# A change to a kernel

A Trainium2 kernel in raw Bass. Each change is traced through the code before it is run; then its result is given, and at the end why.

## The inputs

From the reference program:

~~~python
kernel_name = 'mk_adj_resnorm_d4_adj_r2_a528d3'
~~~

The reference program's inputs, by name, type and shape:

~~~text
x: float32 [4096, 128]
adj: float32 [4096, 4096]
L0_gnn_t: float32 [1]
L0_gnn_alpha: float32 [1]
L0_gnn_W: float32 [128, 128]
L0_gnn_b: float32 [128]
L1_gnn_kernel: float32 [128, 128]
L1_gnn_bias: float32 [128]
L2_gnn_t: float32 []
L2_gnn_alpha: float32 []
L2_gnn_beta: float32 []
L3_gnn_Wq: float32 [128, 128]
L3_gnn_bq: float32 [128]
L3_gnn_Wk: float32 [128, 128]
L3_gnn_bk: float32 [128]
L3_gnn_Wv: float32 [128, 128]
L3_gnn_bv: float32 [128]
L3_gnn_Ws: float32 [128, 128]
L3_gnn_bs: float32 [128]
L3_gnn_Wb: float32 [384, 1]
~~~

## The kernel

This version passes the check below. Parts that the changes do not touch are left out, as marked.

~~~python
from contextlib import ExitStack
import concourse.bass as bass
from concourse import mybir
F32 = mybir.dt.float32
F32R = mybir.dt.float32r
BF16 = mybir.dt.bfloat16
ALU = mybir.AluOpType
ACT = mybir.ActivationFunctionType
AX = mybir.AxisListType
P = 128
N = 4096
D = 128
NT = N // P
CW = 512
NC = N // CW
CT = CW // P
GROUPS = 4
GT = NT // GROUPS
HW = 256
HC = N // HW
HT = HW // P
QW = 1024
NQ = N // QW
HEADS, C = 4, 32
EPS = 1e-5
MASKED = -1.0e30
FLOOR = -1.0e29
def wait(eng, sem, value):
    if isinstance(value, int) and value <= 0:
        return
    eng.wait_ge(sem, value)
def apart(eng, passed):
    eng.sem_inc(passed, 1)
class Chain:
    def __init__(self, eng, sem, per):
        self.eng, self.sem, self.per = eng, sem, per
    def round(self, j):
        self.base, self.k = self.per * j, 0
    def add(self, ins):
        ins.then_inc(self.sem, 1)
        self.k += 1
    def sync(self):
        self.eng.wait_ge(self.sem, self.base + self.k)
    def link(self, ins):
        self.add(ins)
        self.sync()
    def done(self):
        assert self.k == self.per, (self.k, self.per)
def lagged(eng, n, lag, body):
    for j in range(2):
        body(j, j)
    with eng.Fori(1, n // 2) as t:
        for b in range(2):
            body(2 * t + b, b)
    for j in range(n, n + lag):
        body(j, j % 2)
def inside(j, n):
    return not isinstance(j, int) or 0 <= j < n
def graph_layers(nc, a):
    ctx = ExitStack()
    with ctx:
        def sem(name):
            return ctx.enter_context(nc.semaphore(name))
        def sb(name, shape, dt=F32, at=ctx):
            return at.enter_context(nc.sbuf_tensor(name, shape, dt))
        def ps(name, shape):
            return ctx.enter_context(nc.psum_tensor(name, shape, F32))
        pair = [ps(f"pair{k}", [P, QW]) for k in range(2)]
        turned = [ps(f"turned{k}", [P, CW]) for k in range(3)]
        sums = ps("sums", [P, CW])
        banks = [pair[0][:, 0:CW], pair[0][:, CW:QW], pair[1][:, 0:CW], pair[1][:, CW:QW]]
        xa = sb("xa", [P, N])
        xb = sb("xb", [P, N])
        ident = sb("ident", [P, P])
        stack = sb("stack", [P, C])
        ones = sb("ones", [P, 1])
        w0 = sb("w0", [D, D])
        w1 = sb("w1", [D, D])
        bias0 = sb("bias0", [P, D])
        bias1 = sb("bias1", [P, D])
        wq = sb("wq", [D, D])
        wk = sb("wk", [D, HEADS, 4, C])
        bq = sb("bq", [P, 1])
        bk = sb("bk", [P, HEADS])
        wv = sb("wv", [D, D])
        ws = sb("ws", [D, D])
        bias_v = sb("bias_v", [P, D])
        bias_s = sb("bias_s", [P, D])
        gate_w = sb("gate_w", [P, 3 * D])
# ... lines 90 to 92 left out
        alpha0, alpha2, beta2 = scal[:, 0:1], scal[:, 1:2], scal[:, 2:3]
        keep0, sig_e, sig_d, sig2, negsig2 = (scal[:, k:k + 1] for k in range(3, 8))
# ... lines 95 to 102 left out
        rest_dram = nc.dram_tensor("rest_dram", (2, HC, P, HW), F32, kind="Internal").ap()
        q_dram = nc.dram_tensor("q_dram", (2, HEADS * C, N), F32, kind="Internal").ap()
# ... lines 105 to 109 left out
        keep_xt = sb("keep_xt", [D, N], F32, l01)
        part = [sb(f"part{b}", [P, GROUPS, CW], F32, l01) for b in range(2)]
# ... lines 112 to 124 left out
        mix = [sb(f"mix{k}", [P, 2, HW], F32, l2) for k in range(4)]
        st_hi = [sb(f"st_hi{b}", [D, HW], F32R, l2) for b in range(2)]
        st_lo = [sb(f"st_lo{b}", [D, HW], F32R, l2) for b in range(2)]
        agg2 = sb("agg2", [D, HW], F32, l2)
        lin2 = sb("lin2", [P, HW], F32, l2)
# ... lines 130 to 164 left out
        dots = sb("dots", [P, 5, HT], F32, l3)
        l3.close()
        x_loaded = [sem(f"x_loaded{g}") for g in range(GROUPS)]
        consts_in = sem("consts_in")
        N_CONST = 22
        passed_dve, passed_pool, passed_sp = (sem(f"passed_{e}") for e in ("dve", "pool", "sp"))
        setup_dve = sem("setup_dve")
        setup_act = sem("setup_act")
        setup_pool = sem("setup_pool")
        keep_ready = sem("keep_ready")
        cols_in = [sem(f"cols_in{g}") for g in range(GROUPS)]
        agg_mm = [sem(f"agg_mm{l}") for l in range(2)]
        part_done = sem("part_done")
        agg_out = [sem(f"agg_out{l}") for l in range(2)]
        lin_mm = [sem(f"lin_mm{l}") for l in range(2)]
        lin_chain = [sem(f"lin_chain{l}") for l in range(2)]
        rstd_pool = [sem(f"rstd_pool{l}") for l in range(4)]
# ... lines 182 to 200 left out
        agg2_out = sem("agg2_out")
        nat2 = sem("nat2")
        fin2 = sem("fin2")
# ... lines 204 to 241 left out
        FIN2 = 7
        FIN3 = 8
        PPA, PPD = 5, 7
        PPM = 7
        UNITS = HT * NQ
        LAG2 = UNITS + 3
        STEPS = HEADS * HT
        QUADS = NT // 4
# ... lines 250 to 260 left out
        def tile(jj, s):
            return not isinstance(jj, int) or 0 <= STEPS * jj + s < STEPS * HC
        def order(jj, s, q):
            if s < 0:
                jj, s = jj - 1, s + STEPS
            who, k = take[s, q]
            return who, (n_act if who == "act" else n_dve) * jj + k
        def used(jj, s, q):
            if s < 0:
                jj, s = jj - 1, s + STEPS
            na = max(k for (t, r), (w, k) in take.items() if w == "act" and (t, r) <= (s, q))
            nd = [k for (t, r), (w, k) in take.items() if w == "dve" and (t, r) <= (s, q)]
            return n_act * jj + na + 1, n_dve * jj + (max(nd) + 1 if nd else 0)
        def projections_over(eng):
            for b in range(2):
                eng.wait_ge(q_saved[b], 16 * NC // 2)
                eng.wait_ge(skip_saved[b], 16 * 2 * NC // 2)
        def one(ap):
            return ap.rearrange("o p n -> (o p) n")
        block = ctx.enter_context(nc.Block())
        @block.sync
        def _(sp):
            def load(dst, src):
                sp.dma_start(dst, src).then_inc(consts_in, 16)
            def load_cols(j, g):
                src = a_cols[bass.ds(2 * j, 2), :, g * GT:(g + 1) * GT, :].rearrange("h p m n -> p h m n")
                sp.dma_start(cols[g][:, :, :, :], src).then_inc(cols_in[g], 16)
            for g in range(GROUPS):
                m = slice(g * GT * D, (g + 1) * GT * D)
                src = a["x"].rearrange("(t p) d -> p t d", p=P)[:, g * GT:(g + 1) * GT, :]
                sp.dma_start(xa[:, m].rearrange("p (t d) -> p t d", d=D), src).then_inc(x_loaded[g], 16)
                load_cols(0, g)
                if g == 0:
                    load(ident[:, :], a["ident"])
                    load(w0[:, :], a["w0_t"])
                    load(bias0[:, :], a["b0"].partition_broadcast(P))
                    for t, name in ((alpha0, "alpha0"), (alpha2, "alpha2"), (beta2, "beta2")):
                        load(t, a[name].partition_broadcast(P))
            load(keep_xt[:, :], a["x_t"])
            for t, name in ((stack, "stack"), (w1, "w1"), (wv, "wv"), (ws, "ws"), (wq, "wq"),
                            (bq, "bq"), (bk, "bk")):
                load(t[:, :], a[name])
            for h in range(HEADS):
                load(wk[:, h, :, :], a["wk"][:, C * h:C * h + C].rearrange("d (o c) -> d o c", o=1)
                     .broadcast_to([D, 4, C]))
            for t, name in ((bias1, "b1"), (bias_v, "bv"), (bias_s, "bs")):
                load(t[:, :], a[name].partition_broadcast(P))
            load(gate_w[:, :], a["wb"].partition_broadcast(P))
            for l in range(2):
                if l == 1:
                    for g in range(GROUPS):
                        sp.wait_ge(agg_mm[0], GROUPS * (NC - 1) + g + 1)
                        sp.wait_ge(part_done, GROUPS * (NC - 1) + g + 1)
                        load_cols(0, g)
                with sp.Fori(1, NC) as j:
                    for g in range(GROUPS):
                        sp.wait_ge(agg_mm[l], GROUPS * (j - 1) + g + 1)
                        if l == 0:
                            sp.wait_ge(part_done, GROUPS * (j - 1) + g + 1)
                        load_cols(j, g)
            def load_rows2(jj, i):
                src = one(a_rows[bass.ds(HT * jj + i, 1), :, :])
                sp.dma_start(rows2[i][:, :], src).then_inc(rows2_in[i], 16)
            def body2(jj, b):
                for u in range(UNITS):
                    if u == 0 and inside(jj, HC):
                        wait(sp, sc2_out, UNITS * jj)
                        load_rows2(jj, 1)
                    if u == NQ and inside(jj, HC) and not (isinstance(jj, int) and jj == HC - 1):
                        wait(sp, sc2_out, UNITS * jj + NQ)
                        load_rows2(jj + 1, 0)
                    if inside(jj - 1, HC):
                        n = UNITS * (jj - 1) + u
                        wait(sp, mix_done, 2 * (n - 3))
                        src = a_cols[bass.ds(jj - 1, 1), :, 4 * u:4 * u + 4, :].rearrange("o p m n -> (o p) m n")
                        sp.dma_start(cols2[u % 4][:, :, :], src).then_inc(cols2_in[u % 4], 16)
# ... lines 337 to 345 left out
            def load_q(jj, h):
                src = q_dram[:, C * h:C * h + C, bass.ds(HW * jj, HW)]
                for pair_ in range(2):
                    dst = qs[h][2 * C * pair_:2 * C * pair_ + 2 * C, :].bitcast(F32)
                    sp.dma_start(dst, src).then_inc(q_in[h], 16)
            def load_rows3(jj, n):
                i, k = n // NQ, n % NQ
                src = one(a_rows[bass.ds(HT * jj + i, 1), :, QW * k:QW * k + QW])
                sp.dma_start(rows3[k % 2][:, :], src).then_inc(rows3_in[k % 2], 16)
            def load_rest(jj):
                src = rest_dram[:, bass.ds(jj, 1), :, :].rearrange("w o p n -> (o p) w n")
                sp.dma_start(rest_in[:, :, :], src).then_inc(rest_loaded, 16)
# ... lines 358 to 372 left out
            def step3(jj):
                for h, quarters in enumerate(((0, 1, 2, 3), (4, 5), (6, 7), ())):
                    if not (isinstance(jj, int) and jj == HC - 1):
                        for n in quarters:
                            sp.wait_ge(mask_done, HT * NQ * (jj + 1) + n - 1)
                            load_rows3(jj + 1, n)
                        sp.wait_ge(sc3_mm, NQ * (STEPS * jj + HT * (h + 1)))
                        load_q(jj + 1, h)
                    if h == 1 and not (isinstance(jj, int) and jj == 0):
                        sp.wait_ge(diff_pool, 2 * jj)
                        apart(sp, passed_sp)
                        sp.wait_ge(dots_done, 4 * jj)
                        apart(sp, passed_sp)
                        load_rest(jj)
# ... lines 387 to 391 left out
        def _(pe):
            for l in range(2):
                x_in, w = (xa, w0) if l == 0 else (xb, w1)
                def body(j, b, l=l, x_in=x_in, w=w):
                    def aggregate(groups):
                        if not inside(j, NC):
                            return
                        for g in groups:
                            if g == 0:
                                wait(pe, agg_out[l], j - 1)
                            pe.wait_ge(cols_in[g], 16 * (j + 1 + NC * l))
                            if isinstance(j, int) and j == 0:
                                if l == 0:
                                    pe.wait_ge(x_loaded[g], 16)
                                else:
                                    pe.wait_ge(lin_chain[0], CHAIN01[0] * (g + 1) * GT // CT)
                            for m in range(GT):
                                t = g * GT + m
                                mm = pe.matmul(pair[b][:, 0:CW].rearrange("p (h n) -> p h n", h=2),
                                               x_in[:, t * D:(t + 1) * D], cols[g][:, :, m, :],
                                               start=(t == 0), stop=(t == NT - 1))
                            mm.then_inc(agg_mm[l], 1)
                    aggregate((0,))
                    if inside(j - 1, NC):
                        o = 1 - b
                        if isinstance(j, int) and j == 1 and l == 0:
                            pe.wait_ge(consts_in, 16 * N_CONST)
                            pe.wait_ge(setup_pool, 2)
                        pe.wait_ge(agg_out[l], j)
                        wait(pe, lin_chain[l], CHAIN01[l] * (j - 2))
                        for i in range(CT):
                            mm = pe.matmul(turned[o][:, i * P:(i + 1) * P], agg[o][:, i * P:(i + 1) * P], w[:, :],
                                           start=True, stop=True)
                        if l == 0:
                            pe.wait_ge(part_done, GROUPS * j)
                            if inside(j - 2, NC):
                                pe.wait_ge(lin_chain[0], CHAIN01[0] * (j - 2) + 2)
                            for i in range(CT):
                                for g in range(GROUPS):
                                    mm = pe.matmul(sums[:, i:i + 1], part[o][:, g, i * P:(i + 1) * P], ones[:, :],
                                                   start=(g == 0), stop=(g == GROUPS - 1))
                        mm.then_inc(lin_mm[l], 1)
                    aggregate(range(1, GROUPS))
                    if l == 1 and inside(j - 1, NC):
                        pe.wait_ge(xn_done, CT * j)
                        wait(pe, lo_done, j - 1)
                        for i in range(CT):
                            mm = pe.transpose(turned[2][:, i * P:(i + 1) * P], xn[:, i * P:(i + 1) * P], ident[:, :])
                        mm.then_inc(xn_turn, 1)
                lagged(pe, NC, 1, body)
            def turn(r, slot, v, s):
                wait(pe, mix_done, r - 1)
                for m in range(2):
                    t = 4 * v + 2 * s + m
                    for i in range(HT):
                        mm = pe.transpose(turned[slot][:, m * HW + i * P:m * HW + (i + 1) * P],
                                          prob[turn.b][i][:, t * P:(t + 1) * P], ident[:, :])
                mm.then_inc(turn2, 1)
            def mix_product(r, v, s):
                pe.wait_ge(mix_done, r + 1)
                for m in range(2):
                    t = 4 * v + 2 * s + m
                    mm = pe.matmul(sums[:, 0:HW], xa[:, t * D:(t + 1) * D], mix[(2 * v + s) % 4][:, m, :],
                                   start=(t == 0), stop=(t == NT - 1))
                mm.then_inc(mix_mm, 1)
            def body2(jj, b):
                for u in range(UNITS):
                    i, k = divmod(u, NQ)
                    tau = UNITS * jj + u
                    v = (u - LAG2) % UNITS
                    c = jj + (u - LAG2) // UNITS
                    r = 2 * (tau - LAG2)
                    def scores(half_):
                        if not inside(jj, HC):
                            return
                        if half_ == 0:
                            if u == 0:
                                pe.wait_ge(st_done, 2 * (jj + 1))
                            wait(pe, sc2_out, tau - 1)
                        m = slice(k * QW + half_ * CW, k * QW + (half_ + 1) * CW)
                        o = pair[k % 2][:, half_ * CW:(half_ + 1) * CW]
                        rows = slice(i * P, (i + 1) * P)
                        pe.matmul(o, st_hi[b][:, rows], xn_hi[:, m], start=True, stop=False)
                        pe.matmul(o, st_lo[b][:, rows], xn_hi[:, m], start=False, stop=False)
                        mm = pe.matmul(o, st_hi[b][:, rows], xn_lo[:, m], start=False, stop=True)
                        if half_ == 1:
                            mm.then_inc(sc2_mm, 1)
                    turn.b = (b + (u - LAG2) // UNITS) % 2
                    scores(0)
                    if inside(c, HC):
                        if v == 0:
                            pe.wait_ge(scaled2, HT * (c + 1))
                        turn(r, 0, v, 0)
                    if inside(c - (v == 0), HC):
                        mix_product(r - 1, (v - 1) % UNITS, 1)
                    scores(1)
                    if inside(c, HC):
                        turn(r + 1, 1, v, 1)
                        if v == 0:
                            wait(pe, agg2_out, c)
                        mix_product(r, v, 0)
                    if u == 5 and inside(jj - 2, HC):
                        pe.wait_ge(agg2_out, jj - 1)
                        wait(pe, fin2, FIN2 * (jj - 2))
                        for i2 in range(HT):
                            mm = pe.transpose(turned[2][:, i2 * P:(i2 + 1) * P], agg2[:, i2 * P:(i2 + 1) * P], ident[:, :])
                        mm.then_inc(nat2, 1)
            pe.wait_ge(lo_done, NC)
            pe.wait_ge(hi_done, NC)
# ... lines 501 to 566 left out
            def head_natural(jj, g):
                gg = HEADS * jj + g
                pe.wait_ge(headt_out, gg + 1)
                for i in range(HT):
                    mm = pe.matmul(sums[:, C * i:C * i + C], headt[:, i * P:(i + 1) * P], stack[:, :],
                                   start=True, stop=True)
                mm.then_inc(head_nat, 1)
            def step3(jj, s):
                h, i = divmod(s, HT)
                def scores(k):
                    if tile(jj, s):
                        scores3(jj, h, i, k)
                def turns(lag, quads):
                    if tile(jj, s - lag):
                        turns3(jj, s - lag, quads)
                def products(lag, quads):
                    if tile(jj, HT * (h - lag)):
                        values(jj, h - lag, quads)
                scores(0)
                turns(2, (3,))
                if i == 1:
                    products(1, (0, 1))
                turns(2, (4,))
                if i == 0:
                    products(2, (6,))
                turns(2, (5,))
                scores(1)
                if i == 0:
                    products(2, (7,))
                if i == 1:
                    products(1, (2,))
                turns(2, (6,))
                scores(2)
                if i == 1:
                    products(1, (3,))
                turns(2, (7,))
                turns(1, (0,))
                scores(3)
                turns(1, (2, 1))
                if i == 0 and tile(jj, HT * (h - 2)):
                    head_natural(jj, h - 2)
                if i == 1:
                    products(1, (4, 5))
# ... lines 610 to 617 left out
                step3(HC, s)
        @block.scalar
        def _(act):
            act.wait_ge(consts_in, 16 * N_CONST)
            act.activation(sig_e, alpha2, ACT.Exp, scale=-1.0).then_inc(setup_act, 1)
            def body1(j, b):
                if inside(j - 1, NC):
                    act.wait_ge(lin_chain[1], CHAIN01[1] * j)
                    wait(act, rn_pool, 2 * (j - 1))
                    for i in range(CT):
                        act.activation(sq[:, i * P:(i + 1) * P], xa[:, bass.ds(CW * (j - 1) + i * P, P)],
                                       ACT.Square, accum_out=ssq[:, 0, i:i + 1]).then_inc(sq_done, 1)
                if inside(j, NC):
                    act.wait_ge(agg_mm[1], GROUPS * (j + 1))
                    wait(act, lin_mm[1], j - 1)
                    act.copy(agg[b][:, :], pair[b][:, 0:CW]).then_inc(agg_out[1], 1)
                if inside(j - 1, NC):
                    act.wait_ge(xn_turn, j)
                    act.copy(xn_hi[:, bass.ds(CW * (j - 1), CW)], turned[2][:, :]).then_inc(hi_done, 1)
            lagged(act, NC, 1, body1)
            def exp_scale(jj, b, i):
                n = HT * jj + i
                act.wait_ge(max2, n + 1)
                act.activation(prob[b][i][:, :], prob[b][i][:, :], ACT.Exp, bias=negmax2[:, i:i + 1],
                               accum_out=den2[:, i:i + 1]).then_inc(exp2, 1)
                act.wait_ge(exp2, n + 1)
                act.wait_ge(nrm_chain, 3 * (n + 1))
                act.activation(prob[b][i][:, :], prob[b][i][:, :], ACT.Copy,
                               scale=nrm2[:, 2, i:i + 1]).then_inc(scaled2, 1)
            def body2(jj, b):
                if inside(jj - 1, HC):
                    exp_scale(jj - 1, 1 - b, 1)
                if inside(jj - 2, HC):
                    act.wait_ge(mix_mm, 2 * UNITS * (jj - 1))
                    wait(act, nat2, jj - 2)
                    act.copy(agg2[:, :], sums[:, 0:HW]).then_inc(agg2_out, 1)
                if inside(jj, HC):
                    exp_scale(jj, b, 0)
            lagged(act, HC, 2, body2)
            act.wait_ge(x3_done, HC)
            def project(j, b):
                if inside(j, NC):
                    wait(act, x3_turn, j - 1)
                    act.copy(x3c[b][:, :], xb[:, bass.ds(CW * j, CW)]).then_inc(x3c_done, 1)
                if inside(j, NC):
                    act.wait_ge(x3_turn, j + 1)
                    wait(act, pp_mm, PPM * (j - 1))
                    act.copy(x3t[b][:, :], sums[:, :]).then_inc(x3t_done, 1)
                if inside(j - 1, NC):
                    c = 1 - b
# ... lines 668 to 675 left out
            def exps(jj, s, half_):
                sg = STEPS * jj + s
                h, i = divmod(s % STEPS, HT)
                if half_ == 0:
                    act.wait_ge(max3, sg + 1)
                m = slice(half_ * N // 2, (half_ + 1) * N // 2)
                act.activation(score[s % 2][:, m], score[s % 2][:, m], ACT.Exp, bias=negmax3[:, s % 2:s % 2 + 1],
                               accum_out=den3[:, h, half_, i:i + 1]).then_inc(exp3, 1)
            def out_of_psum(jj, s, quads):
                for q in quads:
                    who, n = order(jj, s, q)
                    if who == "act":
                        act.wait_ge(turn_a, n + 1)
                        i = s % HT
                        act.copy(probt[:, 4 * q:4 * q + 4, i * P:(i + 1) * P],
                                 turned[take[s % STEPS, q][1] % 2][:, :].rearrange("p (m n) -> p m n", m=4))\
                            .then_inc(ev_a, 1)
            def step3(jj, s):
                h, i = divmod(s, HT)
                if tile(jj, s - 1):
                    exps(jj, s - 1, 0)
                if i == 0 and tile(jj, HT * (h - 2)):
                    gg = HEADS * jj + h - 2
                    act.wait_ge(pv_mm, gg + 1)
                    wait(act, head_nat, gg)
                    act.copy(headt[:, :], sums[:, 0:HW]).then_inc(headt_out, 1)
                if tile(jj, s - 2):
                    out_of_psum(jj, s - 2, range(4, QUADS))
                if tile(jj, s - 1):
                    exps(jj, s - 1, 1)
                    out_of_psum(jj, s - 1, range(4))
                if s == 4 and tile(jj, -1):
                    act.wait_ge(dots_done, 4 * jj)
                    act.activation(dots[:, 2, :], dots[:, 1, :], ACT.Exp, scale=-1.0).then_inc(gate_act, 1)
            for s in range(STEPS):
                if s == 1:
                    projections_over(act)
                step3(0, s)
            with act.Fori(1, HC) as jj:
                for s in range(STEPS):
# ... lines 716 to 719 left out
        def _(pool):
            pool.memset(ones[:, :], 1.0).then_inc(setup_pool, 1)
            pool.memset(half[:, :], -0.5).then_inc(setup_pool, 1)
            pool.wait_ge(setup_pool, 2)
            def inverse_root(out, tmp, in_, least, op, n, sem_, count):
                apart(pool, passed_pool)
                pool.tensor_scalar(tmp, in_, least, None, op).then_inc(sem_, 1)
                pool.wait_ge(sem_, count + 1)
                pool.tensor_tensor(out, tmp, half[:, 0:1].to_broadcast([P, n]), ALU.pow).then_inc(sem_, 1)
            for l in range(2):
                def body(j, b, l=l):
                    if inside(j - 1, NC):
                        pool.wait_ge(lin_chain[l], CHAIN01[l] * j - 4)
                        inverse_root(rstd[:, :], var_e[:, :], mv[:, :, 1], EPS, ALU.add, CT, rstd_pool[l], 2 * (j - 1))
                        if l == 1:
                            pool.wait_ge(sq_done, CT * j)
                            inverse_root(ssq[:, 2, :], ssq[:, 1, :], ssq[:, 0, :], 1e-16, ALU.max, CT, rn_pool, 2 * (j - 1))
                lagged(pool, NC, 1, body)
                if l == 0:
                    pool.wait_ge(lin_chain[0], CHAIN01[0] * NC)
                    inverse_root(dis[:, :], dis_t[:, :], rowsum[:, :], 1.0, ALU.max, NT, dis_done, 0)
            pool.wait_ge(lo_done, 1)
            pool.wait_ge(hi_done, 1)
            def body2(jj, b):
                if inside(jj, HC):
                    wait(pool, sc2_mm, UNITS * (jj - 1))
                    pool.tensor_copy(st_hi[b][:, :], xn_hi[:, bass.ds(HW * jj, HW)].bitcast(F32)).then_inc(st_done, 1)
                    pool.tensor_copy(st_lo[b][:, :], xn_lo[:, bass.ds(HW * jj, HW)].bitcast(F32)).then_inc(st_done, 1)
                if inside(jj - 2, HC):
                    pool.wait_ge(fin2, FIN2 * (jj - 1))
                    inverse_root(rstd[:, 0:HT], var_e[:, 0:HT], mv[:, 0:HT, 1], EPS, ALU.add, HT, rstd_pool[2], 2 * (jj - 2))
            lagged(pool, HC, 2, body2)
            def store(j, b):
                pool.wait_ge(pp_dve, PPD * j + 3)
                for c in range(2):
                    dst = one(rest_dram[0, bass.ds(2 * j + c, 1), :, :])
                    pool.dma_start(dst, skip_out[b][:, c * HW:(c + 1) * HW]).then_inc(skip_saved[b], 16)
                pool.dma_start(q_dram[:, :, bass.ds(CW * j, CW)].rearrange("w p n -> p w n"),
                               q_out[b][:, :, :].bitcast(F32)).then_inc(q_saved[b], 16)
# ... lines 759 to 766 left out
            def residual3(jj):
                pool.wait_ge(att_done, HEADS * HT * (jj + 1))
                pool.wait_ge(rest_loaded, 16 * (jj + 1))
                wait(pool, fin3, FIN3 * jj)
                pool.tensor_tensor(diff[:, :], skip_in, att[:, :], ALU.subtract).then_inc(diff_pool, 1)
                pool.tensor_tensor(base[:, :], att[:, :], x3_in, ALU.add).then_inc(diff_pool, 1)
# ... lines 773 to 784 left out
            def step3(jj, b):
                last = isinstance(jj, int) and jj >= HC - 1
                first = isinstance(jj, int) and jj == 0
                if not last:
                    masks3(jj + 1, 1 - b, range(0, 3))
                if not first:
                    residual3(jj - 1)
                if not last:
                    masks3(jj + 1, 1 - b, range(3, 6))
                if not first:
                    finish3(jj - 1)
                if not last:
                    masks3(jj + 1, 1 - b, range(6, HT * NQ))
# ... lines 798 to 809 left out
            pool.wait_ge(stored, 16 * HC)
        @block.vector
        def _(dve):
            def setup():
                dve.wait_ge(consts_in, 16 * N_CONST)
                for g in range(GROUPS):
                    dve.wait_ge(x_loaded[g], 16)
                dve.tensor_scalar(keep0, alpha0, -1.0, 1.0, ALU.mult, ALU.add).then_inc(setup_dve, 1)
                dve.wait_ge(setup_dve, 1)
                dve.tensor_scalar(keep_xt[:, :], keep_xt[:, :], keep0, None, ALU.mult).then_inc(setup_dve, 1)
                dve.tensor_tensor(gate_out[:, :], gate_w[:, 0:D], gate_w[:, 2 * D:3 * D], ALU.add).then_inc(setup_dve, 1)
                dve.tensor_tensor(gate_skip[:, :], gate_w[:, D:2 * D], gate_w[:, 2 * D:3 * D], ALU.subtract).then_inc(setup_dve, 1)
                dve.wait_ge(setup_act, 1)
                dve.tensor_scalar(sig_d, sig_e, 1.0, None, ALU.add).then_inc(setup_dve, 1)
                dve.wait_ge(setup_dve, 5)
                dve.reciprocal(sig2, sig_d).then_inc(setup_dve, 1)
                dve.wait_ge(setup_dve, 6)
                dve.tensor_scalar(negsig2, sig2, -1.0, None, ALU.mult).then_inc(setup_dve, 1)
                dve.wait_ge(setup_dve, 7)
            for l in range(2):
                x_res, x_out = (xa, xb) if l == 0 else (xb, xa)
                chain = Chain(dve, lin_chain[l], CHAIN01[l])
                def body(j, b, l=l, x_res=x_res, x_out=x_out, chain=chain):
                    def row_sums(groups):
                        if l == 0 and inside(j, NC):
                            for g in groups:
                                if g == 0:
                                    wait(dve, lin_mm[0], j - 1)
                                dve.wait_ge(cols_in[g], 16 * (j + 1))
                                dve.tensor_reduce(part[b][:, g, :].rearrange("p (h n) -> p h n", h=2),
                                                  cols[g][:, :, :, :].rearrange("p h m n -> p h n m"),
                                                  AX.X, ALU.add).then_inc(part_done, 1)
                    row_sums(range(2))
                    if inside(j - 1, NC):
# ... lines 844 to 877 left out
                        if l == 1:
# ... lines 879 to 881 left out
                            for i in range(CT):
                                dve.tensor_scalar(xn[:, i * P:(i + 1) * P], xa[:, bass.ds(CW * (j - 1) + i * P, P)],
                                                  ssq[:, 2, i:i + 1], None, ALU.mult).then_inc(xn_done, 1)
                    row_sums(range(2, GROUPS))
                    if l == 0 and isinstance(j, int) and j == 0:
                        setup()
                    if l == 0 and inside(j, NC):
                        dve.wait_ge(agg_mm[0], GROUPS * (j + 1))
                        dve.scalar_tensor_tensor(agg[b][:, :], pair[b][:, 0:CW], alpha0,
                                                 keep_xt[:, bass.ds(CW * j, CW)], ALU.mult, ALU.add)\
                            .then_inc(agg_out[0], 1)
# ... lines 893 to 919 left out
            def body2(jj, b):
                for u in range(UNITS):
                    i, k = divmod(u, NQ)
                    tau = UNITS * jj + u
                    v = (u - LAG2) % UNITS
                    c = jj + (u - LAG2) // UNITS
                    r = 2 * (tau - LAG2)
                    if inside(c, HC):
                        mix_tiles(r, 0, v, 0, c)
                    if u == 1 and inside(jj - 1, HC):
                        norm2(jj - 1, 1)
                    if u == 5 and inside(jj, HC):
                        norm2(jj, 0)
                    if inside(jj, HC):
                        dve.wait_ge(sc2_mm, tau + 1)
                        if k == 0:
                            dve.wait_ge(rows2_in[i], 16 * (jj + 1))
                        wait(dve, turn2, 2 * UNITS * (jj - 2) + 4 * k + 4)
                        apart(dve, passed_dve)
                        m = slice(k * QW, (k + 1) * QW)
                        dve.tensor_tensor_reduce(prob[b][i][:, m], pair[k % 2][:, :], rows2[i][:, m], beta2, -3.0e38,
                                                 ALU.mult, ALU.max, qmax2[:, i, k:k + 1]).then_inc(sc2_out, 1)
                        if k == NQ - 1:
                            dve.wait_ge(sc2_out, tau + 1)
                            dve.tensor_reduce(negmax2[:, i:i + 1], qmax2[:, i, :], AX.X, ALU.max, negate=True)\
                                .then_inc(max2, 1)
                    if inside(c, HC):
                        mix_tiles(r + 1, 1, v, 1, c)
                    if u == 6 and inside(jj - 2, HC):
                        fin.round(jj - 2)
                        dve.wait_ge(nat2, jj - 1)
                        for i2 in range(HT):
                            fin.add(dve.tensor_scalar(lin2[:, i2 * P:(i2 + 1) * P], turned[2][:, i2 * P:(i2 + 1) * P],
                                                      dis[:, bass.ds(HT * (jj - 2) + i2, 1)], None, ALU.mult))
                        fin.sync()
                        fin.link(dve.scalar_tensor_tensor(res2[:, :], xa[:, bass.ds(HW * (jj - 2), HW)], negsig2,
                                                          lin2[:, :], ALU.mult, ALU.add))
                        for i2 in range(HT):
                            fin.add(dve.bn_stats(stats[:, i2, :], res2[:, i2 * P:(i2 + 1) * P]))
                        fin.sync()
                        apart(dve, passed_dve)
                        for i2 in range(HT):
                            fin.add(dve.bn_aggr(mv[:, i2, :], stats[:, i2, :]))
                        fin.done()
                    if u == 7 and inside(jj - 2, HC):
                        dve.wait_ge(fin2, FIN2 * (jj - 1))
                        dve.wait_ge(rstd_pool[2], 2 * (jj - 1))
                        for i2 in range(HT):
                            ins = dve.tensor_scalar(xb[:, bass.ds(HW * (jj - 2) + i2 * P, P)],
                                                    res2[:, i2 * P:(i2 + 1) * P], mv[:, i2, 0:1], rstd[:, i2:i2 + 1],
                                                    ALU.subtract, ALU.mult)
                        ins.then_inc(x3_done, 1)
# ... lines 972 to 1009 left out
            def out_of_psum(jj, s, q):
                if (s % STEPS, q) in take and take[s % STEPS, q][0] == "dve":
                    _, n = order(jj, s, q)
                    i = s % HT
                    dve.wait_ge(turn_d, n + 1)
                    dve.tensor_copy(probt[:, 4 * q:4 * q + 4, i * P:(i + 1) * P],
                                    turned[2][:, :].rearrange("p (m n) -> p m n", m=4)).then_inc(ev_d, 1)
            def step3(jj, b, s):
                h, i = divmod(s, HT)
                live = tile(jj, s)
                def out(lag, q):
                    if tile(jj, s - lag):
                        out_of_psum(jj, s - lag, q)
                group = i == 0 and tile(jj, HT * (h - 2))
                gg, hd = HEADS * jj + h - 2, (h - 2) % HEADS
# ... lines 1025 to 1082 left out
                    fin.done()
            for jj in range(2):
                for s in range(STEPS):
                    if (jj, s) == (0, 1):
                        projections_over(dve)
                    step3(jj, jj, s)
            with dve.Fori(1, HC // 2) as t:
                for b in range(2):
# ... lines 1091 to 1095 left out
_OUT = (N, D)
def kernel(**inputs):
# ... lines 1098 to 1102 left out
    arrays = {
# ... lines 1104 to 1111 left out
        "bq": f["L3_gnn_bq"].reshape(P, 1), "bk": np.tile(f["L3_gnn_bk"].reshape(HEADS, C).T, (4, 1)),
# ... lines 1113 to 1117 left out
        "stack": np.tile(np.eye(C, dtype=np.float32), (4, 1)),
# ... lines 1119 to 1121 left out
    args = {k: nc.dram_tensor(f"in_{k}", v.shape, mybir.dt.from_np(v.dtype), kind="ExternalInput").ap()
            for k, v in arrays.items()}
    args["out"] = nc.dram_tensor("out_x", _OUT, F32, kind="ExternalOutput").ap()
# ... lines 1125 to 1128 left out
~~~

## The check

Each version is built for the chip and then run in the instruction-level simulator with its race detector on. The run must end, and the outputs must be finite and agree with the reference within bounds. A version can fail by a data race, a semaphore race, a deadlock, NaN or inf, wrong values, a read of memory that it has not written, or a refusal by the build. The simulator fills memory that was never written with NaN and refuses most reads of bytes that still belong to an earlier tile.

## Change 1, to the kernel above

~~~diff
--- before.py
+++ after.py
@@ -68,6 +68,7 @@
         pair = [ps(f"pair{k}", [P, QW]) for k in range(2)]
         turned = [ps(f"turned{k}", [P, CW]) for k in range(3)]
         sums = ps("sums", [P, CW])
+        mix_sums = [sums, turned[2]]
         banks = [pair[0][:, 0:CW], pair[0][:, CW:QW], pair[1][:, 0:CW], pair[1][:, CW:QW]]
         xa = sb("xa", [P, N])
         xb = sb("xb", [P, N])
@@ -165,8 +166,11 @@
         dots = sb("dots", [P, 5, HT], F32, l3)
         l3.close()
         x_loaded = [sem(f"x_loaded{g}") for g in range(GROUPS)]
-        consts_in = sem("consts_in")
-        N_CONST = 22
+        early_in = sem("early_in")
+        N_EARLY = 4
+        late_in = sem("late_in")
+        N_LATE = 17
+        keep_in = sem("keep_in")
         passed_dve, passed_pool, passed_sp = (sem(f"passed_{e}") for e in ("dve", "pool", "sp"))
         setup_dve = sem("setup_dve")
         setup_act = sem("setup_act")
@@ -175,6 +179,7 @@
         cols_in = [sem(f"cols_in{g}") for g in range(GROUPS)]
         agg_mm = [sem(f"agg_mm{l}") for l in range(2)]
         part_done = sem("part_done")
+        part_added = sem("part_added")
         agg_out = [sem(f"agg_out{l}") for l in range(2)]
         lin_mm = [sem(f"lin_mm{l}") for l in range(2)]
         lin_chain = [sem(f"lin_chain{l}") for l in range(2)]
@@ -280,39 +285,46 @@
         block = ctx.enter_context(nc.Block())
         @block.sync
         def _(sp):
-            def load(dst, src):
-                sp.dma_start(dst, src).then_inc(consts_in, 16)
+            def load_early(dst, src):
+                sp.dma_start(dst, src).then_inc(early_in, 16)
+            def load_late(dst, src):
+                sp.dma_start(dst, src).then_inc(late_in, 16)
             def load_cols(j, g):
                 src = a_cols[bass.ds(2 * j, 2), :, g * GT:(g + 1) * GT, :].rearrange("h p m n -> p h m n")
                 sp.dma_start(cols[g][:, :, :, :], src).then_inc(cols_in[g], 16)
+            def load_keep(j):
+                m = bass.ds(CW * j, CW)
+                sp.dma_start(keep_xt[:, m], a["x_t"][:, m]).then_inc(keep_in, 16)
+            load_early(alpha0, a["alpha0"].partition_broadcast(P))
             for g in range(GROUPS):
                 m = slice(g * GT * D, (g + 1) * GT * D)
                 src = a["x"].rearrange("(t p) d -> p t d", p=P)[:, g * GT:(g + 1) * GT, :]
                 sp.dma_start(xa[:, m].rearrange("p (t d) -> p t d", d=D), src).then_inc(x_loaded[g], 16)
                 load_cols(0, g)
-                if g == 0:
-                    load(ident[:, :], a["ident"])
-                    load(w0[:, :], a["w0_t"])
-                    load(bias0[:, :], a["b0"].partition_broadcast(P))
-                    for t, name in ((alpha0, "alpha0"), (alpha2, "alpha2"), (beta2, "beta2")):
-                        load(t, a[name].partition_broadcast(P))
-            load(keep_xt[:, :], a["x_t"])
-            for t, name in ((stack, "stack"), (w1, "w1"), (wv, "wv"), (ws, "ws"), (wq, "wq"),
-                            (bq, "bq"), (bk, "bk")):
-                load(t[:, :], a[name])
-            for h in range(HEADS):
-                load(wk[:, h, :, :], a["wk"][:, C * h:C * h + C].rearrange("d (o c) -> d o c", o=1)
-                     .broadcast_to([D, 4, C]))
-            for t, name in ((bias1, "b1"), (bias_v, "bv"), (bias_s, "bs")):
-                load(t[:, :], a[name].partition_broadcast(P))
-            load(gate_w[:, :], a["wb"].partition_broadcast(P))
+            load_keep(0)
+            load_early(ident[:, :], a["ident"])
+            load_early(w0[:, :], a["w0_t"])
+            load_early(bias0[:, :], a["b0"].partition_broadcast(P))
             for l in range(2):
                 if l == 1:
+                    for t, name in ((stack, "stack"), (w1, "w1"), (wv, "wv"), (ws, "ws"), (wq, "wq"),
+                                    (bq, "bq"), (bk, "bk")):
+                        load_late(t[:, :], a[name])
+                    for h in range(HEADS):
+                        load_late(wk[:, h, :, :], a["wk"][:, C * h:C * h + C].rearrange("d (o c) -> d o c", o=1)
+                                  .broadcast_to([D, 4, C]))
+                    for t, name in ((bias1, "b1"), (bias_v, "bv"), (bias_s, "bs")):
+                        load_late(t[:, :], a[name].partition_broadcast(P))
+                    load_late(gate_w[:, :], a["wb"].partition_broadcast(P))
+                    for t, name in ((alpha2, "alpha2"), (beta2, "beta2")):
+                        load_late(t, a[name].partition_broadcast(P))
                     for g in range(GROUPS):
                         sp.wait_ge(agg_mm[0], GROUPS * (NC - 1) + g + 1)
                         sp.wait_ge(part_done, GROUPS * (NC - 1) + g + 1)
                         load_cols(0, g)
                 with sp.Fori(1, NC) as j:
+                    if l == 0:
+                        load_keep(j)
                     for g in range(GROUPS):
                         sp.wait_ge(agg_mm[l], GROUPS * (j - 1) + g + 1)
                         if l == 0:
@@ -414,22 +426,24 @@
                     aggregate((0,))
                     if inside(j - 1, NC):
                         o = 1 - b
-                        if isinstance(j, int) and j == 1 and l == 0:
-                            pe.wait_ge(consts_in, 16 * N_CONST)
-                            pe.wait_ge(setup_pool, 2)
+                        if isinstance(j, int) and j == 1:
+                            if l == 0:
+                                pe.wait_ge(early_in, 16 * N_EARLY)
+                                pe.wait_ge(setup_pool, 2)
+                            else:
+                                pe.wait_ge(late_in, 16 * N_LATE)
                         pe.wait_ge(agg_out[l], j)
                         wait(pe, lin_chain[l], CHAIN01[l] * (j - 2))
                         for i in range(CT):
                             mm = pe.matmul(turned[o][:, i * P:(i + 1) * P], agg[o][:, i * P:(i + 1) * P], w[:, :],
                                            start=True, stop=True)
                         if l == 0:
-                            pe.wait_ge(part_done, GROUPS * j)
+                            pe.wait_ge(part_added, (GROUPS - 1) * j)
                             if inside(j - 2, NC):
                                 pe.wait_ge(lin_chain[0], CHAIN01[0] * (j - 2) + 2)
                             for i in range(CT):
-                                for g in range(GROUPS):
-                                    mm = pe.matmul(sums[:, i:i + 1], part[o][:, g, i * P:(i + 1) * P], ones[:, :],
-                                                   start=(g == 0), stop=(g == GROUPS - 1))
+                                mm = pe.matmul(sums[:, i:i + 1], part[o][:, 0, i * P:(i + 1) * P], ones[:, :],
+                                               start=True, stop=True)
                         mm.then_inc(lin_mm[l], 1)
                     aggregate(range(1, GROUPS))
                     if l == 1 and inside(j - 1, NC):
@@ -447,11 +461,11 @@
                         mm = pe.transpose(turned[slot][:, m * HW + i * P:m * HW + (i + 1) * P],
                                           prob[turn.b][i][:, t * P:(t + 1) * P], ident[:, :])
                 mm.then_inc(turn2, 1)
-            def mix_product(r, v, s):
+            def mix_product(r, v, s, b):
                 pe.wait_ge(mix_done, r + 1)
                 for m in range(2):
                     t = 4 * v + 2 * s + m
-                    mm = pe.matmul(sums[:, 0:HW], xa[:, t * D:(t + 1) * D], mix[(2 * v + s) % 4][:, m, :],
+                    mm = pe.matmul(mix_sums[b][:, 0:HW], xa[:, t * D:(t + 1) * D], mix[(2 * v + s) % 4][:, m, :],
                                    start=(t == 0), stop=(t == NT - 1))
                 mm.then_inc(mix_mm, 1)
             def body2(jj, b):
@@ -482,19 +496,20 @@
                         if v == 0:
                             pe.wait_ge(scaled2, HT * (c + 1))
                         turn(r, 0, v, 0)
-                    if inside(c - (v == 0), HC):
-                        mix_product(r - 1, (v - 1) % UNITS, 1)
+                    before = inside(c - (v == 0), HC)
+                    if before:
+                        if v == 1:
+                            wait(pe, fin2, FIN2 * (c - 1))
+                        mix_product(r - 2, (v - 1) % UNITS, 0, (turn.b + (v == 0)) % 2)
                     scores(1)
                     if inside(c, HC):
                         turn(r + 1, 1, v, 1)
-                        if v == 0:
-                            wait(pe, agg2_out, c)
-                        mix_product(r, v, 0)
+                    if before:
+                        mix_product(r - 1, (v - 1) % UNITS, 1, (turn.b + (v == 0)) % 2)
                     if u == 5 and inside(jj - 2, HC):
                         pe.wait_ge(agg2_out, jj - 1)
-                        wait(pe, fin2, FIN2 * (jj - 2))
                         for i2 in range(HT):
-                            mm = pe.transpose(turned[2][:, i2 * P:(i2 + 1) * P], agg2[:, i2 * P:(i2 + 1) * P], ident[:, :])
+                            mm = pe.transpose(mix_sums[b][:, i2 * P:(i2 + 1) * P], agg2[:, i2 * P:(i2 + 1) * P], ident[:, :])
                         mm.then_inc(nat2, 1)
             pe.wait_ge(lo_done, NC)
             pe.wait_ge(hi_done, NC)
@@ -618,7 +633,14 @@
                 step3(HC, s)
         @block.scalar
         def _(act):
-            act.wait_ge(consts_in, 16 * N_CONST)
+            def body0(j, b):
+                act.wait_ge(keep_in, 16 * (j + 1))
+                if isinstance(j, int) and j == 0:
+                    act.wait_ge(setup_dve, 1)
+                m = bass.ds(CW * j, CW)
+                act.activation(keep_xt[:, m], keep_xt[:, m], ACT.Copy, scale=keep0).then_inc(keep_ready, 1)
+            lagged(act, NC, 0, body0)
+            act.wait_ge(late_in, 16 * N_LATE)
             act.activation(sig_e, alpha2, ACT.Exp, scale=-1.0).then_inc(setup_act, 1)
             def body1(j, b):
                 if inside(j - 1, NC):
@@ -650,7 +672,7 @@
                 if inside(jj - 2, HC):
                     act.wait_ge(mix_mm, 2 * UNITS * (jj - 1))
                     wait(act, nat2, jj - 2)
-                    act.copy(agg2[:, :], sums[:, 0:HW]).then_inc(agg2_out, 1)
+                    act.copy(agg2[:, :], mix_sums[b][:, 0:HW]).then_inc(agg2_out, 1)
                 if inside(jj, HC):
                     exp_scale(jj, b, 0)
             lagged(act, HC, 2, body2)
@@ -703,13 +725,13 @@
                     out_of_psum(jj, s - 2, range(4, QUADS))
                 if tile(jj, s - 1):
                     exps(jj, s - 1, 1)
+                    if isinstance(jj, int) and (jj, s) == (0, 1):
+                        projections_over(act)
                     out_of_psum(jj, s - 1, range(4))
                 if s == 4 and tile(jj, -1):
                     act.wait_ge(dots_done, 4 * jj)
                     act.activation(dots[:, 2, :], dots[:, 1, :], ACT.Exp, scale=-1.0).then_inc(gate_act, 1)
             for s in range(STEPS):
-                if s == 1:
-                    projections_over(act)
                 step3(0, s)
             with act.Fori(1, HC) as jj:
                 for s in range(STEPS):
@@ -728,12 +750,22 @@
                 pool.tensor_tensor(out, tmp, half[:, 0:1].to_broadcast([P, n]), ALU.pow).then_inc(sem_, 1)
             for l in range(2):
                 def body(j, b, l=l):
+                    def add_sums(groups):
+                        if l == 0 and inside(j, NC):
+                            for g in groups:
+                                pool.wait_ge(part_done, GROUPS * j + g + 1)
+                                if g > 1:
+                                    pool.wait_ge(part_added, (GROUPS - 1) * j + g - 1)
+                                pool.tensor_tensor(part[b][:, 0, :], part[b][:, 0, :], part[b][:, g, :], ALU.add)\
+                                    .then_inc(part_added, 1)
+                    add_sums((1,))
                     if inside(j - 1, NC):
                         pool.wait_ge(lin_chain[l], CHAIN01[l] * j - 4)
                         inverse_root(rstd[:, :], var_e[:, :], mv[:, :, 1], EPS, ALU.add, CT, rstd_pool[l], 2 * (j - 1))
                         if l == 1:
                             pool.wait_ge(sq_done, CT * j)
                             inverse_root(ssq[:, 2, :], ssq[:, 1, :], ssq[:, 0, :], 1e-16, ALU.max, CT, rn_pool, 2 * (j - 1))
+                    add_sums((2, 3))
                 lagged(pool, NC, 1, body)
                 if l == 0:
                     pool.wait_ge(lin_chain[0], CHAIN01[0] * NC)
@@ -810,22 +842,19 @@
             pool.wait_ge(stored, 16 * HC)
         @block.vector
         def _(dve):
+            dve.wait_ge(early_in, 16)
+            dve.tensor_scalar(keep0, alpha0, -1.0, 1.0, ALU.mult, ALU.add).then_inc(setup_dve, 1)
             def setup():
-                dve.wait_ge(consts_in, 16 * N_CONST)
-                for g in range(GROUPS):
-                    dve.wait_ge(x_loaded[g], 16)
-                dve.tensor_scalar(keep0, alpha0, -1.0, 1.0, ALU.mult, ALU.add).then_inc(setup_dve, 1)
-                dve.wait_ge(setup_dve, 1)
-                dve.tensor_scalar(keep_xt[:, :], keep_xt[:, :], keep0, None, ALU.mult).then_inc(setup_dve, 1)
+                dve.wait_ge(late_in, 16 * N_LATE)
                 dve.tensor_tensor(gate_out[:, :], gate_w[:, 0:D], gate_w[:, 2 * D:3 * D], ALU.add).then_inc(setup_dve, 1)
                 dve.tensor_tensor(gate_skip[:, :], gate_w[:, D:2 * D], gate_w[:, 2 * D:3 * D], ALU.subtract).then_inc(setup_dve, 1)
                 dve.wait_ge(setup_act, 1)
                 dve.tensor_scalar(sig_d, sig_e, 1.0, None, ALU.add).then_inc(setup_dve, 1)
+                dve.wait_ge(setup_dve, 4)
+                dve.reciprocal(sig2, sig_d).then_inc(setup_dve, 1)
                 dve.wait_ge(setup_dve, 5)
-                dve.reciprocal(sig2, sig_d).then_inc(setup_dve, 1)
+                dve.tensor_scalar(negsig2, sig2, -1.0, None, ALU.mult).then_inc(setup_dve, 1)
                 dve.wait_ge(setup_dve, 6)
-                dve.tensor_scalar(negsig2, sig2, -1.0, None, ALU.mult).then_inc(setup_dve, 1)
-                dve.wait_ge(setup_dve, 7)
             for l in range(2):
                 x_res, x_out = (xa, xb) if l == 0 else (xb, xa)
                 chain = Chain(dve, lin_chain[l], CHAIN01[l])
@@ -883,9 +912,16 @@
                                 dve.tensor_scalar(xn[:, i * P:(i + 1) * P], xa[:, bass.ds(CW * (j - 1) + i * P, P)],
                                                   ssq[:, 2, i:i + 1], None, ALU.mult).then_inc(xn_done, 1)
                     row_sums(range(2, GROUPS))
-                    if l == 0 and isinstance(j, int) and j == 0:
-                        setup()
+                    if isinstance(j, int) and j == 0:
+                        if l == 0:
+                            dve.wait_ge(setup_dve, 1)
+                            dve.wait_ge(early_in, 16 * N_EARLY)
+                            for g in range(GROUPS):
+                                dve.wait_ge(x_loaded[g], 16)
+                        else:
+                            setup()
                     if l == 0 and inside(j, NC):
+                        dve.wait_ge(keep_ready, j + 1)
                         dve.wait_ge(agg_mm[0], GROUPS * (j + 1))
                         dve.scalar_tensor_tensor(agg[b][:, :], pair[b][:, 0:CW], alpha0,
                                                  keep_xt[:, bass.ds(CW * j, CW)], ALU.mult, ALU.add)\
@@ -949,7 +985,7 @@
                         fin.round(jj - 2)
                         dve.wait_ge(nat2, jj - 1)
                         for i2 in range(HT):
-                            fin.add(dve.tensor_scalar(lin2[:, i2 * P:(i2 + 1) * P], turned[2][:, i2 * P:(i2 + 1) * P],
+                            fin.add(dve.tensor_scalar(lin2[:, i2 * P:(i2 + 1) * P], mix_sums[b][:, i2 * P:(i2 + 1) * P],
                                                       dis[:, bass.ds(HT * (jj - 2) + i2, 1)], None, ALU.mult))
                         fin.sync()
                         fin.link(dve.scalar_tensor_tensor(res2[:, :], xa[:, bass.ds(HW * (jj - 2), HW)], negsig2,
@@ -1018,6 +1054,8 @@
                 h, i = divmod(s, HT)
                 live = tile(jj, s)
                 def out(lag, q):
+                    if isinstance(jj, int) and (jj, s, lag) == (0, 1, 1):
+                        projections_over(dve)
                     if tile(jj, s - lag):
                         out_of_psum(jj, s - lag, q)
                 group = i == 0 and tile(jj, HT * (h - 2))
@@ -1083,8 +1121,6 @@
                     fin.done()
             for jj in range(2):
                 for s in range(STEPS):
-                    if (jj, s) == (0, 1):
-                        projections_over(dve)
                     step3(jj, jj, s)
             with dve.Fori(1, HC // 2) as t:
                 for b in range(2):
~~~

### Trace

1. Diff in order:
- `mix_sums = [sums, turned[2]]`: two PSUM accumulators.
- `consts_in` splits into `early_in` (4 DMAs), `late_in` (17) and `keep_in` (one DMA per chunk); `part_added` is new.
- sync: `alpha0` is issued first, `keep_xt` comes in 8 column pieces, and the late constants are issued after layer 0.
- tensor: waits are split, `sums` takes one matmul per column block, mix products lag by one unit, and the banks alternate.
- scalar: `body0` scales `keep_xt`, `agg2` is copied from `mix_sums[b]`, and `projections_over` moves.
- gpsimd: `add_sums` folds `part[b]` groups into group 0.
- vector: `keep0` comes first, `setup` moves to layer 1, and there are waits on `keep_ready`, a new `lin2` source and a moved `projections_over`.

2. Constant counts. Early is alpha0, ident, w0, bias0 = 4. Late is 7 + 4 + 3 + 1 + 2 = 17. With `keep_xt` the old total is 22, so the totals agree. `setup_dve` runs keep0 = 1, gates = 3, sig_d = 4, sig2 = 5, negsig2 = 6, which matches waits 4, 5, 6.

3. Does any read come before its late load? `w1` is read by tensor after `late_in >= 272` at l = 1, j = 1. Scalar waits for 272 before `alpha2`. Vector runs `setup()` at l = 1, j = 0, ahead of later constants. `setup_act` comes after `body0`, which needs only `keep_in` and `setup_dve >= 1`; vector increments that before anything else. Sync issues the late loads before it waits on `agg_mm[0]`. No cycle appears.

4. Partial waits on `early_in`. Vector opens with `dve.wait_ge(early_in, 16)` and then reads `alpha0`. Sync issues `load_early(alpha0, ...)`, then the four x pieces and four `load_cols(0, g)`, `load_keep(0)`, then `load_early` of ident, w0 and bias0. Can anything hold those three back until alpha0 has landed? No `sp.wait_ge` stands anywhere between them. All four DMAs can be in flight, each adding up to 16 on one semaphore, for a total of 64.
The Trainium skill's DMA page says that completion is not FIFO per issuing engine, and that two DMAs in flight on one semaphore can fill each other's count. The value 16 can be, for example, 15 from alpha0 and 1 from ident, or 16 from ident alone. Issuing alpha0 first gives no completion order. The later wait for 64 on vector comes after `keep0` has been computed, so it does not repair the read. The wait at 16 can be met by different increments.

5. The same question for `keep_in`. Scalar waits `keep_in >= 16 * (j + 1)`. Sync issues `load_keep(0)`, then three early loads, then enters `Fori(1, NC)`, whose first statement is `load_keep(j)` with j = 1. No wait separates pieces 0 and 1. Value 16 for j = 0 may hold increments of piece 1, so columns 0..511 may be incomplete when `act.activation(keep_xt[:, m], ...)` reads them.
Middle trip, j = 4: `load_keep(4)` follows the waits of trip 3, `agg_mm[0] >= 4 * 2 + g + 1`, so chunk 2 is aggregated. Aggregating chunk 2 from group 0 required `agg_out[0] >= 1`, hence `keep_ready >= 1`, so only piece 0 is known consumed. Piece 3 need not have landed when piece 4 starts. The same holds at j = 7. This is a second place of the same kind.

6. Do the old waits in printed code share that shape? `consts_in` was only waited at its full total. `x_loaded[g]` has one DMA each. `cols_in[g]` is reissued only after `agg_mm` and `part_done` show the previous one consumed. `late_in` is waited only at 272. The partial waits are new with this change.

7. Row sums. For chunk j, gpsimd adds group 1 after `part_done >= 4j + 2`, then waits `part_added >= 3j + 1` for group 2 and `3j + 2` for group 3. Tensor waits `3 * j` for chunk j - 1, i.e. all three adds. Vector rewrites group 0 of the same slot after `lin_mm[0] >= j - 1`, which covers chunk j - 2's matmuls and, through them, the adds. Both operands are in SBUF, legal for gpsimd. Vector computes groups 0 and 1 of chunk j before its chain on j - 1, and the gpsimd root comes after `add_sums((1,))` only, so no cycle forms.

8. Mix banks. Chunk c has parity `turn.b`. At v = 0 the products belong to chunk c - 1, and `(turn.b + 1) % 2` gives that. Scalar copies chunk jj - 2 from `mix_sums[b]`, the same parity. The last product of chunk jj - 2 is in body jj at u = 3, and the transpose into that bank is at u = 5 after `agg2_out >= jj - 1`. Chunk jj first writes the bank at v = 1 in body jj + 1, after `fin2 >= 7 * (jj - 1)`, which covers vector's reads for chunk jj - 2. For the last chunk 15, jj = 17, u = 3 gives c = 16 and `inside(15, HC)` holds. Product arguments r - 2 and r - 1 wait for `mix_done` r - 1 and r. The reuse wait inside `mix_tiles` is left out.

9. Moved `projections_over`: scalar now runs `exps(0, 0, ...)` before it, and vector part of step (0, 1). `probt` writes stay behind it. Whether `score` overlaps the stored projection buffers lies in left-out allocations, so nothing rests on it.

10. Weighing. Steps 4 and 5 give waits that increments of several unordered DMAs can meet. The one on `early_in` is vector's first instruction and is present on every schedule, since nothing orders the DMAs sharing it; the value faults depend on timing, the semaphore fault does not. The forecast is that the race detector reports a semaphore race, on `early_in` at 16 or on `keep_in` at 16, before anything else.

Verdict before the run: it fails with a semaphore race (chance of passing: 7 in 100).

### Result

The version failed with a semaphore race.

~~~text
SemaphoreRace: SP (I-62) increments semaphore 104:early_in from 16 to 32 and is not ordered after DVE (I-5174)'s wait for it >= 16, which can be met by SP (I-52) (incremented it to 16) and also by this update: on hardware the wait may pass after either.
~~~

## Trying a fix

Step 4 found it: DVE (I-5174) waits for early_in at 16, met by SP (I-52) or by SP (I-62), which takes it from 16 to 32. Each later DMA must be issued after the earlier count is complete. Step 5's `keep_in` needs that same order.

~~~diff
--- before.py
+++ after.py
@@ -303,4 +303,5 @@
                 load_cols(0, g)
             load_keep(0)
+            sp.wait_ge(early_in, 16)
             load_early(ident[:, :], a["ident"])
             load_early(w0[:, :], a["w0_t"])
@@ -325,4 +326,5 @@
                 with sp.Fori(1, NC) as j:
                     if l == 0:
+                        sp.wait_ge(keep_in, 16 * j)
                         load_keep(j)
                     for g in range(GROUPS):
~~~

Every increment past 16 on `early_in`, and past 16 * j on `keep_in`, now follows the increments that the partial waits count. Totals stay 64 and 128, and both new waits need only DMAs already issued, so no cycle arises. The main risk is a fault hidden so far: the moved `projections_over`, whose buffers lie in left-out lines, or the changed mix schedule. The traced counts make a pass the likelier outcome. Chance of passing: 77 in 100.

The patched version passed the check.

The run confirms that the two added waits leave no reported race or deadlock; the patched version was not run on a chip. The patch cures the fault and keeps the split. It gives up an overlap: sync sends `ident` and what follows only after `alpha0` has landed, and each `keep_xt` piece only after the earlier ones. The "must" in the try is too strict: ordering the later DMAs after vector's wait at 16, or giving `alpha0` a semaphore of its own, would also remove the race on `early_in`. No run tested the `keep_in` hunk alone. Only the forecast's risk touched left-out lines.

## Why change 1 failed

The rule that decides the case: an increment that a `>=` wait did not count is safe when it is ordered after the wait or after the increments that the wait counted. The Trainium skill's DMA page says why issue order gives neither, since completion is not FIFO per issuing engine. Before the change, the single `consts_in` was waited only at its full 352.

A chip could be harmed: `keep0` could be computed from an `alpha0` that has not fully landed, and the later full wait does not recompute it. How often that would happen was not run.

The trace in hindsight. The forecast before the first run was right, and step 4 decided it.

Step 3 is false in "Sync issues the late loads before it waits on `agg_mm[0]`": the layer 0 loop has already waited on it up to 4 * 6 + 3 + 1 = 28. No cycle follows, since layer 0 needs nothing from `late_in`.

Step 5 is false in "only piece 0 is known consumed". `agg_mm[0] >= 12` needs group 3 of chunk 2, which tensor issues after `agg_out[0] >= 2`, so pieces 0 and 1 have both been read. Under this fault scalar's waits on `keep_in` do not by themselves show that either had landed when it was read. Its fault stands by the code; the message does not report it, and the patched version lacks it.

Step 6 is too wide in "only after `agg_mm` and `part_done`": inside the layer 1 loop sync waits on `agg_mm[1]` alone. That is enough there, since vector computes row sums from `cols` only in layer 0.

Steps 8 and 9 touch left-out lines; the pass with those parts unchanged settles them for the simulator only.

To carry over. Where several DMAs raise one semaphore, check for every `>=` wait below its final total that each DMA the wait does not count is held back until the wait has passed or the increments it counts have all arrived; issuing the needed load first does not order its completion.
